# A change to a kernel

A Trainium2 kernel in raw Bass. Each change is traced through the code before it is run; then its result is given, and at the end why.

## The inputs

From the reference program:

~~~python
kernel_name = 'mk_lm_tower_d4_tok_ids1024_r4_df70fe'
~~~

The reference program's inputs, by name, type and shape:

~~~text
x: int32 [4, 512]
L0_tok_embeddings: float32 [8000, 256]
L0_attn_Wq: float32 [256, 256]
L0_attn_Wk: float32 [64, 256]
L0_attn_Wv: float32 [64, 256]
L0_attn_Wo: float32 [256, 256]
L0_attn_q_gamma: float32 [64]
L0_attn_k_gamma: float32 [64]
L0_ffn_norm1_w: float32 [256]
L0_ffn_w1: float32 [1024, 256]
L0_ffn_act_scale: float32 [1]
L0_ffn_act_bias: float32 [1]
L0_ffn_norm2_w: float32 [1024]
L0_ffn_w2: float32 [256, 1024]
L1_attn_Wq1: float32 [256, 256]
L1_attn_Wq2: float32 [256, 256]
L1_attn_Wk1: float32 [256, 256]
L1_attn_Wk2: float32 [256, 256]
L1_attn_Wv: float32 [256, 512]
L1_attn_Wc: float32 [512, 256]
L1_attn_lq1: float32 [16, 16]
L1_attn_lk1: float32 [16, 16]
L1_attn_lq2: float32 [16, 16]
L1_attn_lk2: float32 [16, 16]
L1_ffn_w_gate: float32 [768, 256]
L1_ffn_w_up: float32 [768, 256]
L1_ffn_w_down: float32 [256, 768]
L2_attn_Wq: float32 [256, 512]
L2_attn_Wkv: float32 [256, 1024]
L2_attn_Wo: float32 [512, 256]
L2_attn_bo: float32 [256]
L2_attn_rel_emb: float32 [32, 8]
L2_ffn_w_gate: float32 [704, 256]
L2_ffn_w_up: float32 [704, 256]
L2_ffn_w_down: float32 [256, 704]
L3_attn_Wq: float32 [256, 256]
L3_attn_bq: float32 [256]
L3_attn_Wk: float32 [256, 256]
L3_attn_bk: float32 [256]
L3_attn_Wv: float32 [256, 256]
L3_attn_bv: float32 [256]
L3_attn_Wo: float32 [256, 256]
L3_attn_bo: float32 [256]
L3_ffn_W_fc: float32 [1024, 256]
L3_ffn_ln_w: float32 [1024]
L3_ffn_ln_b: float32 [1024]
L3_ffn_W_proj: float32 [256, 1024]
~~~

## The kernel

This version passes the check below. Parts that the changes do not touch are left out, as marked.

~~~python
from contextlib import ExitStack
import numpy as np
import concourse.bass as bass
from concourse import mybir
F32 = mybir.dt.float32
BF16 = mybir.dt.bfloat16
I32 = mybir.dt.int32
ALU = mybir.AluOpType
ACT = mybir.ActivationFunctionType
AX = mybir.AxisListType
RMAX = bass.bass_isa.ReduceOp.max
RADD = bass.bass_isa.ReduceOp.add
P = 128
BATCH = 4
SEQ = 512
TOK = BATCH * SEQ
D = 256
KT = D // P
TPB = SEQ // P
NT = TOK // P
VOCAB = 8000
NEG = -1e30
# ... lines 23 to 25 left out
    def __init__(self, eng, sem, base=0):
        self.eng, self.sem, self.base, self.n = eng, sem, base, 0
# ... lines 28 to 31 left out
class Space:
    def __init__(self, nc, stack, tag):
        self.nc, self.stack, self.tag = nc, stack, tag
    def sb(self, name, shape, dt=F32):
        return self.stack.enter_context(self.nc.sbuf_tensor(f"{self.tag}_{name}", shape, dt))
    def ps(self, name, shape, dt=F32):
        return self.stack.enter_context(self.nc.psum_tensor(f"{self.tag}_{name}", shape, dt))
    used = []
    def sem(self, name):
        sem = self.stack.enter_context(self.nc.semaphore(f"{self.tag}_{name}"))
        Space.used.append(sem.num)
        return sem
# ... lines 44 to 54 left out
        def _(pool):
            for run in runs:
                pool.sem_clear(run)
def bcast(ap, axis, shape):
    return ap.unsqueeze(axis).to_broadcast(shape)
# ... lines 60 to 71 left out
        self.half = s.sb("ln_half", [P, NT])
# ... lines 73 to 95 left out
    def root(self, act):
        act.wait_ge(self.var_ready, 1)
        act.activation(self.std[:], self.var[:], ACT.Sqrt).then_inc(self.std_ready, 1)
    def tile(self, dve, out, h, i):
        one = bass.ds(i, 1)
        return dve.tensor_scalar(out, h[:, one, :].rearrange("p a d -> p (a d)"), self.mean[:, one],
                                 self.rstd[:, one], ALU.subtract, ALU.mult)
# ... lines 103 to 105 left out
        norm = Norm(s)
        xn = s.sb("xn", [P, TPB, D])
        xt = s.sb("xt", [P, KT, SEQ])
        parts = s.sb("parts", [P, 4, 3, SEQ], BF16)
# ... lines 110 to 113 left out
        normed, turned, xt_ready = s.sem("normed"), s.sem("turned"), s.sem("xt_ready")
# ... lines 115 to 117 left out
        v_done, v_copied, ready = s.sem("v_done"), s.sem("v_copied"), s.sem("loaded")
        heads_v, dv = w["heads_v"], w["dv"]
        nv = 384 if kind == "norm_rope" else heads_v * dv
        plain, rope, norm_rope = kind == "plain", kind == "rope", kind == "norm_rope"
        loads, mats = [], []
# ... lines 123 to 159 left out
        wv = weight("wv", w["wv"], [P, KT, nv])
# ... lines 161 to 184 left out
                def normalise(b, first):
                    if not first:
                        dve.wait_ge(turned, 2 * b)
                    for t in range(TPB):
                        ins = norm.tile(dve, xn[:, t, :], h, b * TPB + t)
                    ins.then_inc(normed, 1)
# ... lines 191 to 262 left out
                def take_x(b):
                    for k in range(KT):
                        act.wait_ge(turned, 2 * b + k + 1)
                        act.activation(xt[:, k, :], xt_ps[:, k, :], ACT.Copy).then_inc(xt_ready, 1)
# ... lines 267 to 330 left out
                def turn_x(b):
                    pe.wait_ge(normed, b + 1)
                    pe.wait_ge(xt_ready, 2 * b)
                    for k in range(KT):
                        for t in range(TPB):
                            ins = pe.transpose(xt_ps[:, k, t * P:(t + 1) * P], xn[:, t, k * P:(k + 1) * P],
                                               ident[:])
                        ins.then_inc(turned, 1)
# ... lines 339 to 380 left out
def attend(nc, tag, h, ident, ident_bf, ones, masks, v_all, q_dram, k_dram, w, a):
    U, d, dv, maps = a["units"], a["d"], a["dv"], a["maps"]
    heads = U // maps
    HD = heads * dv
    NCH = HD // P
    biased, shared = a.get("bias_table") is not None, a.get("shared", False)
    wide = d == 64
# ... lines 388 to 393 left out
    QB = [TPB - 1 - j for j in range(TPB)]
    NK = [len(key_tiles[qb]) * P for qb in QB]
    OFF = [sum(NK[:j]) for j in range(TPB)]
    SEEN = [(kb * P, P * (1 + max(qb for qb in range(TPB) if kb in key_tiles[qb]))) for kb in range(TPB)]
    KU = 1 if shared else U
# ... lines 399 to 406 left out
        probs = s.sb("probs", [P, sum(NK)])
        top = s.sb("top", [P, 2, TPB])
        pt = s.sb("pt", [P, TPB, SEQ])
# ... lines 410 to 412 left out
        inv = s.sb("inv", [P, 2, TPB])
# ... lines 414 to 417 left out
        wo = s.sb("wo", [P, NCH, D])
        s_ps = s.ps("s_ps", [P, TPB, SEQ])
        pt_ps = s.ps("pt_ps", [P, 2, SEQ])
        o_ps = s.ps("o_ps", [P, 2, SEQ])
# ... lines 422 to 425 left out
            bo = s.sb("bo", [1, D])
# ... lines 427 to 442 left out
        ready = s.sem("loaded")
        scored, maxed, exped, turned = s.sem("scored"), s.sem("maxed"), s.sem("exped"), s.sem("turned")
        copied = [s.sem("copied_even"), s.sem("copied_odd")]
        weighed, finished, chain = s.sem("weighed"), s.sem("finished"), s.sem("chain")
        o_turned, o_copied, y_done, y_added = s.sem("o_turned"), s.sem("o_copied"), s.sem("y_done"), s.sem("y_added")
        o_ready, v_ready, taken, backed = s.sem("o_ready"), s.sem("v_ready"), s.sem("taken"), s.sem("backed")
# ... lines 449 to 451 left out
        loads = [(wo[:], w["wo"])]
# ... lines 453 to 596 left out
                                if a["window"] and len(key_tiles[qb]) == 2:
# ... lines 598 to 760 left out
                def add(b):
                    for t in range(TPB):
                        dve.wait_ge(y_done, b * TPB + t + 1)
                        row = h[:, bass.ds(b * TPB + t, 1), :].rearrange("p a d -> p (a d)")
                        dve.tensor_tensor(row, row, s_ps[:, t, 0:D], ALU.add).then_inc(y_added, 1)
# ... lines 766 to 770 left out
def attend_turned(nc, tag, h, ident, ident_bf, ones, masks, v_all, q_dram, k_dram, m_dram, w, a):
    U, d, dv, maps = a["units"], a["d"], a["dv"], a["maps"]
    heads = U // maps
    HD = heads * dv
    NCH = HD // P
    E = dv + 1
    ROWS = 96
    GU, RING, LEAD = 8, a["ring"], 6
    GP = GU // 2
    PB = U // 2
    NP = BATCH * PB
    NG = BATCH * U // GU
    CL = a["pairs_together"]
    CU = 2 * CL
# ... lines 785 to 787 left out
    NB = CL + 2 if CL == 1 else 4
    OFF = (0, 512, 896, 1152)
    WIDE = 1280
# ... lines 791 to 794 left out
        pt = s.sb("pt", [P, NB, 2, WIDE])
        top = s.sb("top", [P, 2, GU * TPB])
        m_parts = s.sb("m_parts", [GU * TPB, 2, 2, P], BF16)
        o_t = s.sb("o_t", [P, SEQ])
        inv = s.sb("inv", [P, CU, TPB])
# ... lines 800 to 803 left out
        wo = s.sb("wo", [P, NCH, D])
        s_ps = s.ps("s_ps", [P, 4, SEQ])
        st_ps = s.ps("st_ps", [P, 2, SEQ])
        o_ps = s.ps("o_ps", [P, 2, SEQ])
        if w.get("bo") is not None:
            bo = s.sb("bo", [1, D])
# ... lines 810 to 823 left out
        ready, blank, ones_set = s.sem("loaded"), s.sem("blank"), s.sem("ones_set")
        scored, maxed, m_turned = s.sem("scored"), s.sem("maxed"), s.sem("m_turned")
        m_high, m_mid, m_out = s.sem("m_high"), s.sem("m_mid"), s.sem("m_out")
        st_done, exped, masked = s.sem("st_done"), s.sem("exped"), s.sem("masked")
        weighed, taken, backed = s.sem("weighed"), s.sem("taken"), s.sem("backed")
        finished, chain = s.sem("finished"), s.sem("chain")
        o_turned, o_copied, y_done, y_added = s.sem("o_turned"), s.sem("o_copied"), s.sem("y_done"), s.sem("y_added")
# ... lines 831 to 833 left out
        loads = [(wo[:], w["wo"])]
# ... lines 835 to 866 left out
        TURNS = NP + LEAD + 1 + (2 if CL == 2 else 1)
# ... lines 868 to 1031 left out
                def exponent(p, i):
                    n = 6 * p + i
                    if i == 0 and p >= NB:
                        act.wait_ge(weighed, (p - NB) // CL + 1)
                    act.wait_ge(st_done, n + 1)
                    lo, hi = ((0, 512), (512, 896), (896, 1280))[i // 2]
                    act.activation(pt[:, p % NB, i % 2, lo:hi], st_ps[:, n % 2, 0:hi - lo], ACT.Exp).then_inc(exped, 1)
# ... lines 1039 to 1156 left out
                def add(b):
                    for t in range(TPB):
                        dve.wait_ge(y_done, b * TPB + t + 1)
                        row = h[:, bass.ds(b * TPB + t, 1), :].rearrange("p a d -> p (a d)")
                        dve.tensor_tensor(row, row, s_ps[:, t, 0:D], ALU.add).then_inc(y_added, 1)
# ... lines 1162 to 1166 left out
def attend_wide(nc, tag, h, ident, ones, v_all, q_dram, k_dram, table, w, a):
    U, d, dv = a["units"], 64, 64
    HD = U * dv
    NCH = HD // P
    shared, window = a.get("shared", False), a["window"]
    RING = a["ring"]
    PB = U // 2
    NP = BATCH * PB
    EPT = TPB // PB
    KU = 1 if shared else 2
    PAIRS = ((0, 0), (1, 0), (2, 1))
    LARGE = 3e38
    keys = [list(range(max(0, qb - 1) if window else 0, qb + 1)) for qb in range(TPB)]
    NK = [len(k) * P for k in keys]
    rows = [[qb for qb in range(TPB) if kb in keys[qb]] for kb in range(TPB)]
    STEPS = ((3, 2), (1, 0)) if window else ((3,), (2,), (1, 0))
    GROUPS = ((0, 1), (2, 3)) if window else ((0,), (1,), (2, 3))
    NS = len(STEPS)
    N = 2 * NS
    OFF = [sum(NK[:qb]) for qb in range(TPB)]
    AT = [P * sum(len(r) for r in rows[:kb]) for kb in range(TPB)]
    WIDE = sum(NK)
    SPAN = table.shape[2]
    with ExitStack() as stack:
# ... lines 1191 to 1193 left out
        probs = s.sb("probs", [P, 4, WIDE])
        top = s.sb("top", [P, 2, 2, TPB])
        sums = s.sb("sums", [P, 4, 2, TPB])
        pt = s.sb("pt", [P, 2, 2, WIDE])
        o_t = s.sb("o_t", [P, SEQ])
        inv = s.sb("inv", [P, 2, TPB])
        o = s.sb("o", [P, 2, TPB, HD])
        ot = s.sb("ot", [P, HD])
        wo = s.sb("wo", [P, NCH, D])
        s_ps = s.ps("s_ps", [P, 3, SEQ])
        t_ps = s.ps("t_ps", [P, 2, SEQ])
        o_ps = s.ps("o_ps", [P, 2, SEQ])
        y_ps = s.ps("y_ps", [P, SEQ])
        if w.get("bo") is not None:
            bo = s.sb("bo", [1, D])
        stack_in = [s.sem(f"stack_in{r}") for r in range(RING)]
        ready, masked = s.sem("loaded"), s.sem("masked")
        scored, added, exped, turned = s.sem("scored"), s.sem("added"), s.sem("exped"), s.sem("turned")
        copied_act, copied_dve = s.sem("copied_act"), s.sem("copied_dve")
        weighed, taken, backed = s.sem("weighed"), s.sem("taken"), s.sem("backed")
        inverted, finished = s.sem("inverted"), s.sem("finished")
        o_turned, o_copied, y_done, y_added = s.sem("o_turned"), s.sem("o_copied"), s.sem("y_done"), s.sem("y_added")
        loads = [(wo[:], w["wo"])]
# ... lines 1217 to 1233 left out
        TURNS = NP + 3 + PB + 1
        with nc.Block() as block:
            @block.sync
            def _(sp):
                for p in range(NP):
                    if p >= RING:
                        sp.wait_ge(scored, N * (p - RING + 1))
                    for to, src in moves_of(p):
                        sp.dma_start(to, src).then_inc(stack_in[p % RING], 16)
# ... lines 1243 to 1338 left out
            def _(act):
                for to, src in loads:
                    act.dma_start(to, src).then_inc(ready, 16)
                def exponent(p, k):
# ... lines 1343 to 1346 left out
                    for qb in STEPS[k % NS]:
                        row = probs[:, (2 * p + u) % 4, OFF[qb]:OFF[qb] + NK[qb]]
                        act.activation(row, row, ACT.Exp, bias=top[:, p % 2, u, qb:qb + 1], scale=-1.0,
                                       accum_out=sums[:, p % 4, u, qb:qb + 1]).then_inc(exped, 1)
                def copy(p, k):
                    n, u = N * p + k, k // NS
                    kb = GROUPS[k % NS]
                    width = P * sum(len(rows[x]) for x in kb)
# ... lines 1355 to 1364 left out
                def copy_output(i):
                    act.wait_ge(o_turned, i + 1)
                    if i >= 1:
                        act.wait_ge(y_done, i)
                    act.activation(ot[:], y_ps[:, 0:HD], ACT.Copy).then_inc(o_copied, 1)
# ... lines 1370 to 1382 left out
            def _(dve):
                def add(p, k):
                    n, u = N * p + k, k // NS
                    if n == 0 and window:
                        dve.wait_ge(masked, 3)
                    if k % NS == 0 and 2 * p + u >= 4:
                        dve.wait_ge(turned, N * (p - 2) + NS * (u + 1))
                    if k == 0 and p >= 2:
                        dve.wait_ge(exped, 8 * (p - 1))
                    dve.wait_ge(scored, n + 1)
                    at = 0
                    for qb in STEPS[k % NS]:
                        head = 0 if table.shape[1] == 1 else p % PB * 2 + u
                        ins = dve.tensor_tensor_reduce(
                            out=probs[:, (2 * p + u) % 4, OFF[qb]:OFF[qb] + NK[qb]], in0=s_ps[:, n % 3, at:at + NK[qb]],
                            in1=table[:, head, SPAN - NK[qb]:SPAN], scale=-1.0, scalar=LARGE, op0=ALU.add, op1=ALU.min,
                            accum_out=top[:, p % 2, u, qb:qb + 1])
                        at += NK[qb]
                    ins.then_inc(added, 1)
                def copy(p, k):
                    n, u = N * p + k, k // NS
                    kb = GROUPS[k % NS]
                    width = P * sum(len(rows[x]) for x in kb)
                    if k == 1 and p >= 2:
                        dve.wait_ge(weighed, p - 1)
                    dve.wait_ge(turned, n + 1)
                    dve.tensor_copy(pt[:, p % 2, u, AT[kb[0]]:AT[kb[0]] + width],
                                    t_ps[:, n % 2, 0:width]).then_inc(copied_dve, 1)
                def finish(p):
                    b = p // PB
                    dve.wait_ge(exped, 8 * (p + 1))
                    if p >= 1:
                        dve.wait_ge(finished, p)
                    dve.reciprocal(inv[:], sums[:, p % 4]).then_inc(inverted, 1)
                    dve.wait_ge(inverted, p + 1)
                    dve.wait_ge(backed, p + 1)
                    if p % PB == 0 and b >= 2:
                        dve.wait_ge(o_turned, TPB * (b - 1))
                    dve.tensor_tensor(
                        o[:, b % 2, :, p % PB * P:(p % PB + 1) * P].rearrange("p q (u e) -> p q u e", u=2),
                        o_ps[:, p % 2, :].rearrange("p (q u e) -> p q u e", q=TPB, u=2),
                        bcast(inv[:].rearrange("p u q -> p q u"), 3, [P, TPB, 2, dv]), ALU.mult).then_inc(finished, 1)
                def add_output(i):
                    dve.wait_ge(y_done, i + 1)
                    dve.tensor_tensor(h[:, i, :], h[:, i, :], y_ps[:, 0:D], ALU.add).then_inc(y_added, 1)
                for t in range(TURNS):
                    for k in range(N):
                        if t < NP:
                            add(t, k)
                        if 0 <= t - 1 < NP and k % 2 == 1:
                            copy(t - 1, k)
                        if k == NS and 0 <= t - 3 < NP:
                            finish(t - 3)
                        if k == NS - 1 and len(output_of(t)) == 2:
# ... lines 1437 to 1442 stand in the diff
    return eng.tensor_scalar(out, wf, -1.0, None, ALU.max)
def ffn0(nc, h, ident_bf, a):
    H = 1024
    HT = H // P
    with ExitStack() as stack:
        s = Space(nc, stack, "f0")
        norm = Norm(s)
        w1f, w2f = s.sb("w1f", [P, KT, H]), s.sb("w2f", [P, HT, D])
        w1q, w2q = s.sb("w1q", [P, KT, H], BF16), s.sb("w2q", [P, HT, D], BF16)
        n1, n2, affine = s.sb("n1", [P, D]), s.sb("n2", [P, H]), s.sb("affine", [P, 2])
        sums, total = s.sb("sums", [P, 2]), s.sb("total", [P, 2])
        wscale, wback = s.sb("wscale", [P, 2]), s.sb("wback", [P, 2])
        ms, ms_std, ms_rstd = s.sb("ms", [P, NT]), s.sb("ms_std", [P, NT]), s.sb("ms_rstd", [P, NT])
        xn, xm, xq = s.sb("xn", [P, D]), s.sb("xm", [P, D]), s.sb("xq", [P, D], BF16)
        xt, hidden, sq = s.sb("xt", [P, KT, P], BF16), s.sb("hidden", [P, H]), s.sb("sq", [P, H])
        act_h = s.sb("act_h", [P, H])
        weighed, hm, squares = s.sb("weighed", [P, H]), s.sb("hm", [P, H]), s.sb("squares", [P, H])
        hq, ht = s.sb("hq", [P, H], BF16), s.sb("ht", [P, HT, P], BF16)
        top, fac = s.sb("top", [P, 2]), s.sb("fac", [P, 2])
        relu_scale, y_scale = s.sb("relu_scale", [P, 1]), s.sb("y_scale", [P, 1])
        hss, hms, hstd, hrstd = (s.sb("hss", [P, 1]), s.sb("hms", [P, 1]), s.sb("hstd", [P, 1]),
                                 s.sb("hrstd", [P, 1]))
        x_ps = s.ps("x_ps", [P, 2 * SEQ], BF16)
        f_ps, h_ps, y_ps = s.ps("f_ps", [P, H]), s.ps("h_ps", [P, H], BF16), s.ps("y_ps", [P, SEQ])
        ready, w_chain, summed, totalled = s.sem("loaded"), s.sem("w_chain"), s.sem("summed"), s.sem("totalled")
        front_chain, back_chain, cut_w = s.sem("front_chain"), s.sem("back_chain"), s.sem("cut_w")
        xq_ready, x_turned, xt_ready, f_done = (s.sem("xq_ready"), s.sem("x_turned"), s.sem("xt_ready"),
# ... lines 1470 to 1474 left out
        hq_ready, h_turned, ht_ready, y_done, added = (s.sem("hq_ready"), s.sem("h_turned"), s.sem("ht_ready"),
                                                       s.sem("y_done"), s.sem("added"))
# ... lines 1477 to 1480 left out
        with nc.Block() as block:
            @block.sync
            def _(sp):
                for t, n in ((w1f, "L0_w1"), (w2f, "L0_w2"), (n1, "L0_norm1_w"), (n2, "L0_norm2_w"),
                             (affine, "L0_act")):
                    sp.dma_start(t[:], a[n]).then_inc(ready, 16)
            @block.gpsimd
            def _(pool):
                pool.wait_ge(summed, 2)
                pool.partition_all_reduce(total[:], sums[:], P, RADD).then_inc(totalled, 1)
                pool.wait_ge(w_chain, SCALED)
                to_ternary(pool, Chain(pool, w2_chain), w2f[:], wscale[:, 1:2], w2q[:]).then_inc(cut_w2, 1)
            @block.vector
            def _(dve):
# ... lines 1495 to 1502 left out
                dve.wait_ge(ready, 16 * 5)
# ... lines 1504 to 1548 left out
                def add(i):
                    dve.wait_ge(y_done, i + 1)
                    row = h[:, bass.ds(i, 1), :].rearrange("p a d -> p (a d)")
                    dve.scalar_tensor_tensor(out=row, in0=y_ps[:, 0:D], scalar=y_scale[:], in1=row,
                                             op0=ALU.mult, op1=ALU.add).then_inc(added, 1)
                    dve.wait_ge(added, i + 1)
                def turn(i, first, mid, late):
                    if first:
                        front(i)
                    if mid:
                        middle(i - 1, late)
                    elif late:
                        add(i - 2)
                three_tiles(dve, turn)
            @block.scalar
            def _(act):
# ... lines 1565 to 1567 left out
                def turn_x(i):
                    act.wait_ge(x_turned, i + 1)
                    act.activation(xt[:].rearrange("p k t -> p (k t)"), x_ps[:, 0:KT * P],
                                   ACT.Copy).then_inc(xt_ready, 1)
                def activate(i):
# ... lines 1573 to 1582 left out
                    act.activation(act_h[:], sq[:], ACT.Identity, bias=affine[:, 1:2],
                                   scale=affine[:, 0:1]).then_inc(act_ready, 1)
# ... lines 1585 to 1638 left out
def ffn1(nc, h, ident, a):
    HID = 768
    IT = HID // P
    BLOCK = 32
    NW = 3
    FLAT = IT * D
    with ExitStack() as stack:
        s = Space(nc, stack, "f1")
        norm = Norm(s)
# ... lines 1648 to 1655 left out
        xn = pool_a[:].rearrange("p (t d) -> p t d", d=D)
        cut_o = [x[:, 0:IT * SEQ].rearrange("p (i t) -> p i t", t=SEQ) for x in (pool_a, pool_b)]
        xs, xt = s.sb("xs", [P, TPB, D]), s.sb("xt", [P, KT, SEQ])
        tops, tops2 = s.sb("tops", [P, 2, IT * BATCH]), s.sb("tops2", [P, 2, IT])
        top, alltop = s.sb("top", [P, 5]), s.sb("alltop", [P, 5])
        scale, inv = s.sb("scale", [P, 5]), s.sb("inv", [P, 5])
        f_ps, t_ps, y_ps = s.ps("f_ps", [P, 4, SEQ]), s.ps("t_ps", [P, 2, SEQ]), s.ps("y_ps", [P, 2, SEQ])
# ... lines 1663 to 1675 left out
        X, UP, GATE, GATED, O = range(5)
        with nc.Block() as block:
            @block.sync
            def _(sp):
                for n, name in enumerate(("gate", "up", "down")):
                    sp.dma_start(raw[n], a["L1_w" + name].rearrange("p a b -> p (a b)")).then_inc(ready, 16)
# ... lines 1682 to 1881 left out
def ffn2(nc, h, ident, a):
    HID = 704
    IT = (HID + P - 1) // P
    LAST = HID - (IT - 1) * P
    BIG = 1536
# ... lines 1887 to 1917 left out
            def _(sp):
                sp.wait_ge(blank, 2)
                for t, n in ((rg, "L2_wgate"), (ru, "L2_wup")):
                    sp.dma_start(t[:, 0:IT - 1, :], a[n][0:(IT - 1) * P, :].rearrange(
                        "(o p) d -> p o d", p=P)).then_inc(ready, 16)
                    sp.dma_start(t[0:LAST, IT - 1, :], a[n][(IT - 1) * P:HID, :]).then_inc(ready, 16)
                sp.dma_start(rd[:], a["L2_wdown"].rearrange("(o p) d -> p o d", p=P)).then_inc(ready, 16)
            @block.gpsimd
            def _(pool):
                for t in (rg, ru):
                    pool.memset(t[:, IT - 1, :], 0.0).then_inc(blank, 1)
# ... lines 1929 to 1968 left out
                def normalise(i):
                    if i >= 2:
                        act.wait_ge(x_turned, i - 1)
                    act.activation(both[:, i % 2, HID:HID + D], h[:, i, :], ACT.Identity, bias=less[:, i:i + 1],
                                   scale=norm.rstd[:, i:i + 1]).then_inc(xn_ready, 1)
# ... lines 1974 to 2048 left out
def ffn3(nc, h, ident, a):
    H = 1024
    HT = H // P
    with ExitStack() as stack:
# ... lines 2053 to 2076 left out
        with nc.Block() as block:
            @block.sync
            def _(sp):
                for t, n in ((w1, "L3_wfc"), (w2, "L3_wproj"), (ln, "L3_ln")):
                    sp.dma_start(t[:], a[n]).then_inc(ready, 16)
            @block.gpsimd
            def _(pool):
                pool.wait_ge(summed, 2)
                pool.partition_all_reduce(total[:], sums[:], P, RADD).then_inc(totalled, 1)
                pool.wait_ge(w_chain, SCALED)
                to_ternary(pool, Chain(pool, w2_chain), w2[:], wscale[:, 1:2], w2[:]).then_inc(cut_w2, 1)
# ... lines 2088 to 2118 left out
                def weigh(i):
                    dve.wait_ge(h_turned, 2 * i + 2)
                    for k in range(4, HT):
                        dve.tensor_scalar(ht[:, k, :], h_ps[:, 1, (k - 4) * P:(k - 3) * P], ln[:, 0, k:k + 1],
                                          ln[:, 1, k:k + 1], ALU.mult, ALU.add).then_inc(ht_dve, 1)
                def add(i):
                    dve.wait_ge(y_done, i + 1)
                    row = h[:, bass.ds(i, 1), :].rearrange("p a d -> p (a d)")
                    dve.tensor_tensor(row, row, y_ps[:, 0:D], ALU.add).then_inc(added, 1)
# ... lines 2128 to 2138 left out
            def _(act):
                norm.root(act)
                def turn_x(i):
                    act.wait_ge(x_turned, i + 1)
                    act.activation(xt[:].rearrange("p k t -> p (k t)"), x_ps[:, 0:KT * P],
                                   ACT.Copy).then_inc(xt_ready, 1)
# ... lines 2145 to 2148 left out
                def root(i):
                    act.wait_ge(var_ready, i + 1)
                    act.activation(std[:], var[:], ACT.Sqrt).then_inc(std_ready, 1)
                def weigh(i):
                    act.wait_ge(h_turned, 2 * i + 1)
                    for k in range(4):
                        act.activation(ht[:, k, :], h_ps[:, 0, k * P:(k + 1) * P], ACT.Identity,
                                       bias=ln[:, 1, k:k + 1], scale=ln[:, 0, k:k + 1]).then_inc(ht_act, 1)
# ... lines 2157 to 2204 left out
def embed(nc, h, ident, ident_bf, ones, masks, gathered, ids, table):
    with ExitStack() as stack:
# ... lines 2207 to 2211 left out
        row = s.sb("row", [P, NT], I32)
        ids_in, rows_ready = s.sem("ids_in"), s.sem("rows_ready")
        chain, zeroed = s.sem("chain"), s.sem("zeroed")
        with nc.Block() as block:
            @block.sync
            def _(sp):
                sp.dma_start(idx[:], ids).then_inc(ids_in, 16)
            @block.vector
            def _(dve):
# ... lines 2221 to 2226 left out
                dve.tensor_copy(row[:], low[:]).then_inc(rows_ready, 1)
                dve.wait_ge(gathered, 16 * NT)
# ... lines 2229 to 2233 left out
            def _(pool):
                pool.memset(ident[:], 0.0).then_inc(zeroed, 1)
                pool.memset(masks[:], 0.0).then_inc(zeroed, 1)
                pool.wait_ge(zeroed, 2)
                pool.affine_select(out=ident[:], in_=ident[:], compare_op=ALU.not_equal, fill=1.0, base=0,
                                   pattern=[[-1, P]], channel_multiplier=1).then_inc(zeroed, 1)
                pool.affine_select(out=masks[:, 0, :], in_=masks[:, 0, :], compare_op=ALU.is_ge, fill=NEG, base=0,
                                   pattern=[[-1, P]], channel_multiplier=1)
                pool.affine_select(out=masks[:, 1, :], in_=masks[:, 1, :], compare_op=ALU.is_ge, fill=NEG, base=0,
                                   pattern=[[1, P]], channel_multiplier=-1).then_inc(zeroed, 1)
                pool.wait_ge(rows_ready, 1)
                for i in range(NT):
                    pool.indirect_dma_start(
                        out=h[:, i, :], out_offset=None, in_=table[:, :],
                        in_offset=bass.IndirectOffsetOnAxis(ap=row[:, i:i + 1], axis=0)).then_inc(gathered, 16)
def program(nc, a, out):
    Space.used.clear()
    with ExitStack() as stack:
        h = stack.enter_context(nc.sbuf_tensor("h", [P, NT, D], F32))
        ident = stack.enter_context(nc.sbuf_tensor("ident", [P, P], F32))
# ... lines 2254 to 2256 left out
        stored = stack.enter_context(nc.semaphore("out_stored"))
        gathered = stack.enter_context(nc.semaphore("gathered"))
        embed(nc, h, ident, ident_bf, ones, masks, gathered, a["x"], a["L0_tok_embeddings"])
        def parts(name, rows):
            return nc.dram_tensor(name, (3, rows, TOK), BF16, kind="Internal").ap()
        def attention(tag, kind, heads_v, dv, q, k, w1, w2, cfg):
            with ExitStack() as st:
                v_all = st.enter_context(nc.sbuf_tensor(f"{tag}_v", [P, NT, heads_v, dv + 1], F32))
                project_heads(nc, tag + "p", h, ident, ones, v_all, q[0], k[0],
                              dict(w1, heads_v=heads_v, dv=dv), kind)
                if cfg.get("bias") is not None:
                    attend_wide(nc, tag + "a", h, ident, ones, v_all, q[0], k[0], cfg["bias"], w2, cfg)
                elif cfg.get("pairs_together"):
                    groups = BATCH * cfg["units"] // 8
                    m_dram = nc.dram_tensor(tag + "_m", (2, groups, 8 * SEQ), BF16, kind="Internal").ap()
                    attend_turned(nc, tag + "a", h, ident, ident_bf, ones, masks, v_all, q, k, m_dram, w2,
                                  dict(cfg, dv=dv))
                else:
                    attend(nc, tag + "a", h, ident, ident_bf, ones, masks, v_all, q, k, w2, dict(cfg, dv=dv))
        q, k = parts("q0", D), parts("k0", 64)
        with nc.sbuf_tensor("window_mask", [P, 1, 2 * P], F32) as mask:
            attention("l0", "norm_rope", 1, 64, [q], [k],
                      dict(cos=a["rope0_cos"], sin=a["rope0_sin"], gamma=a["L0_gamma"], wv=a["L0_wqkv"]),
                      dict(wo=a["L0_wo"]), dict(units=4, window=True, shared=True, bias=mask, ring=4))
        ffn0(nc, h, ident_bf, a)
        q = [parts("q11", D), parts("q12", D)]
        k = [parts("k11", D), parts("k12", D)]
        attention("l1", "plain", 16, 32, q, k,
                  dict(mats=[(a["L1_wq1"], D, 0.25, q[0]), (a["L1_wk1"], D, 1.0, k[0]),
                             (a["L1_wq2"], D, 0.25, q[1]), (a["L1_wk2"], D, 1.0, k[1])], wv=a["L1_wv"]),
                  dict(wo=a["L1_wc"], lam=[a[f"L1_attn_{n}"].rearrange("(o h) e -> o (h e)", o=1).to_broadcast(
                      [P, 256]) for n in ("lq1", "lk1", "lq2", "lk2")],
                      lambda_init=0.8 - 0.6 * float(np.exp(-0.3))),
                  dict(units=32, d=16, maps=2, pairs_together=1, ring=4))
# ... lines 2291 to 2304 stand in the diff
                  dict(mats=[(a["L3_wq"], 0.25, q), (a["L3_wk"], 1.0, k)], bias=a["L3_bqk"],
                       cos=a["rope3_cos"], sin=a["rope3_sin"], wv=a["L3_wv"], bv=a["L3_bv"]),
                  dict(wo=a["L3_wo"], bo=a["L3_bo"]),
                  dict(units=16, d=16, maps=1, split_heads=True, pairs_together=2, ring=4))
        ffn3(nc, h, ident, a)
        with nc.Block() as block:
            @block.sync
            def _(sp):
                sp.dma_start(out.rearrange("b (t p) d -> p (b t) d", p=P), h[:]).then_inc(stored, 16)
                sp.wait_ge(stored, 16)
BIAS_LEN = SEQ + P
def relative_bias(nc, rel_emb, onehot, bias_dram, table):
    HEADS = 8
    with ExitStack() as stack:
        s = Space(nc, stack, "rel")
        e = s.sb("e", [32, HEADS])
        oh = s.sb("oh", [32, SEQ])
        rows = s.sb("rows", [HEADS, BIAS_LEN])
        flipped = s.sb("flipped", [P, HEADS, SEQ])
        flip = s.sb("flip", [P, P])
        ps = s.ps("ps", [HEADS, SEQ])
        t_ps = s.ps("t_ps", [P, 2, SEQ])
        ready, done, copied, stored = s.sem("loaded"), s.sem("done"), s.sem("copied"), s.sem("stored")
        spread, flip_made, turned, taken = s.sem("spread"), s.sem("flip_made"), s.sem("turned"), s.sem("taken")
        with nc.Block() as block:
            @block.sync
            def _(sp):
                sp.dma_start(e[:], rel_emb).then_inc(ready, 16)
                sp.dma_start(oh[:], onehot).then_inc(ready, 16)
                sp.wait_ge(copied, 2)
                sp.dma_start(bias_dram, rows[:]).then_inc(stored, 16)
                sp.wait_ge(stored, 16)
                sp.dma_start(flipped[:], bass.AP(tensor=bias_dram.tensor, offset=0,
                                                 ap=[[1, P], [BIAS_LEN, HEADS], [1, SEQ]])).then_inc(spread, 16)
            @block.gpsimd
            def _(pool):
                pool.memset(flip[:], 0.0).then_inc(flip_made, 1)
                pool.wait_ge(flip_made, 1)
                pool.affine_select(out=flip[:], in_=flip[:], compare_op=ALU.not_equal, fill=1.0, base=1 - P,
                                   pattern=[[1, P]], channel_multiplier=1).then_inc(flip_made, 1)
            @block.tensor
            def _(pe):
                pe.wait_ge(ready, 32)
                pe.matmul(ps[:], e[:], oh[:], start=True, stop=True).then_inc(done, 1)
                pe.wait_ge(flip_made, 2)
                pe.wait_ge(spread, 16)
                for n in range(HEADS):
                    if n >= 2:
                        pe.wait_ge(taken, n - 1)
                    pe.matmul(t_ps[:, n % 2, :], flip[:], flipped[:, n, :], start=True, stop=True).then_inc(turned, 1)
            @block.vector
            def _(dve):
                dve.memset(rows[:, SEQ:BIAS_LEN], NEG).then_inc(copied, 1)
                dve.wait_ge(done, 1)
                dve.tensor_copy(rows[:, 0:SEQ], ps[:]).then_inc(copied, 1)
                for n in range(HEADS):
                    dve.wait_ge(turned, n + 1)
                    dve.tensor_copy(table[:, n, :], t_ps[:, n % 2, :]).then_inc(taken, 1)
# ... lines 2363 to 2436 left out
~~~

## The check

Each version is built for the chip and then run in the instruction-level simulator with its race detector on. The run must end, and the outputs must be finite and agree with the reference within bounds. A version can fail by a data race, a semaphore race, a deadlock, NaN or inf, wrong values, a read of memory that it has not written, or a refusal by the build. The simulator fills memory that was never written with NaN and refuses most reads of bytes that still belong to an earlier tile.

## Change 1, to the kernel above

~~~diff
--- before.py
+++ after.py
@@ -1437,6 +1437,342 @@
                             add_output(output_of(t)[0])
                     if output_of(t):
                         add_output(output_of(t)[-1])
+def project_rows(nc, tag, h, ident, v_all, q_all, k_all, w):
+    with ExitStack() as stack:
+        s = Space(nc, stack, tag)
+        norm = Norm(s)
+        xn = s.sb("xn", [P, 2, TPB, D])
+        xt = s.sb("xt", [P, 2, KT, SEQ])
+        wq, wk, wv = (s.sb(n, [P, KT, 2 * D]) for n in ("wq", "wk", "wv"))
+        x_ps = s.ps("x_ps", [P, KT, SEQ])
+        p_ps = s.ps("p_ps", [P, 6, SEQ])
+        ready, normed, turned, xt_ready = s.sem("loaded"), s.sem("normed"), s.sem("turned"), s.sem("xt_ready")
+        made, kept_act, kept_dve = s.sem("made"), s.sem("kept_act"), s.sem("kept_dve")
+        PER = 12
+        def product_of(n):
+            b, f = n // PER, n % PER
+            if f < 4:
+                return q_all[:, b * TPB + f, :], w["q_scale"]
+            if f < 8:
+                return k_all[:, b * TPB + f - 4, :], 1.0
+            return v_all[:, b * TPB + f - 8].rearrange("p h e -> p (h e)"), 1.0
+        with nc.Block() as block:
+            @block.sync
+            def _(sp):
+                for t, src in ((wq, w["wq"]), (wk, w["wk"]), (wv, w["wv"])):
+                    sp.dma_start(t[:], src).then_inc(ready, 16)
+            @block.vector
+            def _(dve):
+                norm.statistics(dve, h)
+                def normalise(b):
+                    if b >= 2:
+                        dve.wait_ge(turned, 2 * (b - 1))
+                    for t in range(TPB):
+                        ins = norm.tile(dve, xn[:, b % 2, t, :], h, b * TPB + t)
+                    ins.then_inc(normed, 1)
+                normalise(0)
+                for n in range(BATCH * PER):
+                    if n % PER == 1 and n // PER + 1 < BATCH:
+                        normalise(n // PER + 1)
+                    if n % 2 == 1:
+                        to, scale = product_of(n)
+                        dve.wait_ge(made, n + 1)
+                        dve.tensor_scalar(to, p_ps[:, n % 6, :], scale, None, ALU.mult).then_inc(kept_dve, 1)
+            @block.scalar
+            def _(act):
+                norm.root(act)
+                def take_x(b):
+                    for k in range(KT):
+                        act.wait_ge(turned, 2 * b + k + 1)
+                        act.activation(xt[:, b % 2, k, :], x_ps[:, k, :], ACT.Copy).then_inc(xt_ready, 1)
+                take_x(0)
+                for n in range(BATCH * PER):
+                    if n % 2 == 0:
+                        to, scale = product_of(n)
+                        act.wait_ge(made, n + 1)
+                        act.activation(to, p_ps[:, n % 6, :], ACT.Copy, scale=scale).then_inc(kept_act, 1)
+                    if n % PER == 6 and n // PER + 1 < BATCH:
+                        take_x(n // PER + 1)
+            @block.tensor
+            def _(pe):
+                def turn_x(b):
+                    pe.wait_ge(normed, b + 1)
+                    if b >= 1:
+                        pe.wait_ge(xt_ready, 2 * b)
+                    for k in range(KT):
+                        for t in range(TPB):
+                            ins = pe.transpose(x_ps[:, k, t * P:(t + 1) * P], xn[:, b % 2, t, k * P:(k + 1) * P],
+                                               ident[:])
+                        ins.then_inc(turned, 1)
+                turn_x(0)
+                pe.wait_ge(ready, 48)
+                for n in range(BATCH * PER):
+                    b, f = n // PER, n % PER
+                    if f == 0:
+                        pe.wait_ge(xt_ready, 2 * b + 2)
+                    if n >= 6:
+                        pe.wait_ge(kept_act if n % 2 == 0 else kept_dve, (n - 6) // 2 + 1)
+                    for k in range(KT):
+                        if f < 8:
+                            m = (wq if f < 4 else wk)[:, k, f % 4 * P:(f % 4 + 1) * P]
+                            ins = pe.matmul(p_ps[:, n % 6, :], m, xt[:, b % 2, k, :], start=(k == 0), stop=(k == KT - 1))
+                        else:
+                            ins = pe.matmul(p_ps[:, n % 6, :], xt[:, b % 2, k, (f - 8) * P:(f - 7) * P], wv[:, k, :],
+                                            start=(k == 0), stop=(k == KT - 1))
+                    ins.then_inc(made, 1)
+                    if f == 5 and b + 1 < BATCH:
+                        turn_x(b + 1)
+def attend_rows(nc, tag, h, ident, v_all, q_all, k_all, table, w, a):
+    U, d, dv = a["units"], 64, 64
+    NCH = U * dv // P
+    shared, window = a.get("shared", False), a["window"]
+    PB = U // 2
+    NP = BATCH * PB
+    EPT = TPB // PB
+    LARGE = 3e38
+    keys = [list(range(max(0, qb - 1) if window else 0, qb + 1)) for qb in range(TPB)]
+    NK = [len(k) * P for k in keys]
+    rows = [[qb for qb in range(TPB) if kb in keys[qb]] for kb in range(TPB)]
+    STEPS = ((3, 2), (1, 0)) if window else ((3,), (2,), (1, 0))
+    GROUPS = ((0, 1), (2, 3)) if window else ((0,), (1,), (2, 3))
+    NS = len(STEPS)
+    N = 2 * NS
+    OFF = [sum(NK[:qb]) for qb in range(TPB)]
+    AT = [P * sum(len(r) for r in rows[:kb]) for kb in range(TPB)]
+    WIDE = sum(NK)
+    SPAN = table.shape[2]
+    WEIGH = NS - 2
+    output_at = {}
+    for b in range(BATCH):
+        for q in range(TPB):
+            output_at[(b * PB + PB + 2 + q // EPT) * NS + q % EPT * (NS - 1)] = b * TPB + q
+    TURNS = max(output_at) // NS + 1
+    score_no, output_no = {}, {}
+    for t in range(TURNS):
+        for j in range(NS):
+            for k in (2 * j, 2 * j + 1):
+                if t < NP:
+                    score_no[t, k] = len(score_no) + len(output_no)
+            if t * NS + j in output_at:
+                output_no[output_at[t * NS + j]] = len(score_no) + len(output_no)
+    with ExitStack() as stack:
+        s = Space(nc, stack, tag)
+        probs = s.sb("probs", [P, 4, WIDE])
+        top = s.sb("top", [P, 2, 2, TPB])
+        sums = s.sb("sums", [P, 4, 2, TPB])
+        pt = s.sb("pt", [P, 2, 2, WIDE])
+        inv = s.sb("inv", [P, 2, TPB, 2])
+        spread = s.sb("spread", [P, 2, SEQ])
+        wo = s.sb("wo", [P, NCH, D])
+        s_ps = s.ps("s_ps", [P, 4, SEQ])
+        t_ps = s.ps("t_ps", [P, 2, SEQ])
+        o_ps = s.ps("o_ps", [P, 2, SEQ])
+        has_bo = w.get("bo") is not None
+        if has_bo:
+            bo = s.sb("bo", [P, D])
+        ready, masked, h_ready = s.sem("loaded"), s.sem("masked"), s.sem("h_ready")
+        scored, y_done, taken = s.sem("scored"), s.sem("y_done"), s.sem("taken")
+        exped, turned = s.sem("exped"), s.sem("turned")
+        copied_act, copied_dve = s.sem("copied_act"), s.sem("copied_dve")
+        weighed, inverted, finished = s.sem("weighed"), s.sem("inverted"), s.sem("finished")
+        loads = [(wo[:], w["wo"])]
+        if has_bo:
+            loads.append((bo[:], w["bo"]))
+        def on_act(k):
+            return k % 2 == 0
+        ACT_COPIES, DVE_COPIES = NS + 1, NS
+        def copies(p, k):
+            return p * ACT_COPIES + k // 2 + 1 if on_act(k) else p * DVE_COPIES + k // 2 + 1
+        with nc.Block() as block:
+            @block.sync
+            def _(sp):
+                for to, src in loads:
+                    sp.dma_start(to, src).then_inc(ready, 16)
+            @block.gpsimd
+            def _(pool):
+                if window:
+                    pool.memset(table[:], 0.0).then_inc(masked, 1)
+                    pool.wait_ge(masked, 1)
+                    pool.affine_select(out=table[:, 0, :], in_=table[:, 0, :], compare_op=ALU.is_ge, fill=NEG, base=0,
+                                       pattern=[[1, SPAN]], channel_multiplier=-1).then_inc(masked, 1)
+                    pool.wait_ge(masked, 2)
+                    pool.affine_select(out=table[:, 0, :], in_=table[:, 0, :], compare_op=ALU.is_ge, fill=NEG, base=P,
+                                       pattern=[[-1, SPAN]], channel_multiplier=1).then_inc(masked, 1)
+                if has_bo:
+                    pool.wait_ge(ready, 16 * len(loads))
+                    for i in range(NT):
+                        pool.tensor_tensor(h[:, i, :], h[:, i, :], bo[:], ALU.add).then_inc(h_ready, 1)
+            @block.tensor
+            def _(pe):
+                def score(p, k):
+                    n, u = score_no[p, k], k % 2
+                    if n >= 4:
+                        pe.wait_ge(taken, n - 3)
+                    at = 0
+                    half = slice(u * d, (u + 1) * d)
+                    for qb in STEPS[k // 2]:
+                        ins = pe.matmul(s_ps[:, n % 4, at:at + NK[qb]], q_all[half, p, qb * P:(qb + 1) * P],
+                                        k_all[half, p // PB if shared else p,
+                                              keys[qb][0] * P:keys[qb][0] * P + NK[qb]],
+                                        start=(at == 0), stop=True, skip_group_check=True)
+                        at += NK[qb]
+                    ins.then_inc(scored, 1)
+                def bank(p, k):
+                    n = (N + 1) * p + k
+                    if n >= 2:
+                        q, x = divmod(n - 2, N + 1)
+                        pe.wait_ge(copied_act if on_act(x) else copied_dve, copies(q, x))
+                    return n % 2
+                def turn(p, k):
+                    u = k // NS
+                    if k == 0:
+                        pe.wait_ge(exped, 8 * (p + 1))
+                    slot = bank(p, k)
+                    at = 0
+                    for kb in GROUPS[k % NS]:
+                        for qb in rows[kb]:
+                            lo = OFF[qb] + (kb - keys[qb][0]) * P
+                            ins = pe.transpose(t_ps[:, slot, at:at + P], probs[:, (2 * p + u) % 4, lo:lo + P], ident[:])
+                            at += P
+                    ins.then_inc(turned, 1)
+                def turn_sums(p):
+                    pe.wait_ge(inverted, p + 1)
+                    slot = bank(p, N)
+                    for qb in range(TPB):
+                        ins = pe.transpose(t_ps[:, slot, qb * P:(qb + 1) * P],
+                                           bcast(inv[:, p % 2, qb, :], 2, [P, 2, dv]), ident[:])
+                    ins.then_inc(turned, 1)
+                def weigh(p):
+                    pe.wait_ge(copied_act, copies(p, N - 2))
+                    pe.wait_ge(copied_dve, copies(p, N - 1))
+                    if p >= 2:
+                        pe.wait_ge(finished, p - 1)
+                    for kb in range(TPB):
+                        for u in range(2):
+                            head = 0 if shared else p % PB * 2 + u
+                            n = len(rows[kb]) * P
+                            ins = pe.matmul(
+                                o_ps[u * dv:(u + 1) * dv, p % 2, rows[kb][0] * P:rows[kb][0] * P + n],
+                                v_all[:, p // PB * TPB + kb, head, :], pt[:, p % 2, u, AT[kb]:AT[kb] + n],
+                                start=(kb == 0), stop=(kb == TPB - 1), skip_group_check=True)
+                    ins.then_inc(weighed, 1)
+                def output(i):
+                    n, b, q = output_no[i], i // TPB, i % TPB
+                    if i == 0:
+                        pe.wait_ge(ready, 16 * len(loads))
+                    if q == 0:
+                        pe.wait_ge(finished, PB * (b + 1))
+                    pe.wait_ge(taken, n - 3)
+                    for c in range(NCH):
+                        ins = pe.matmul(s_ps[:, n % 4, 0:D], q_all[:, b * PB + c, q * P:(q + 1) * P], wo[:, c, :],
+                                        start=(c == 0), stop=(c == NCH - 1))
+                    ins.then_inc(y_done, 1)
+                for t in range(TURNS):
+                    for j in range(NS):
+                        if t < NP:
+                            score(t, 2 * j)
+                            score(t, 2 * j + 1)
+                        if 0 <= t - 1 < NP:
+                            turn(t - 1, 2 * j)
+                            turn(t - 1, 2 * j + 1)
+                        if j == WEIGH and 0 <= t - 2 < NP:
+                            weigh(t - 2)
+                        if t * NS + j in output_at:
+                            output(output_at[t * NS + j])
+                    if 0 <= t - 1 < NP:
+                        turn_sums(t - 1)
+            @block.scalar
+            def _(act):
+                def exponent(p, k):
+                    u = k % 2
+                    act.wait_ge(taken, score_no[p, k] + 1)
+                    if k == 0 and p >= 4:
+                        act.wait_ge(inverted, p - 3)
+                    for qb in STEPS[k // 2]:
+                        row = probs[:, (2 * p + u) % 4, OFF[qb]:OFF[qb] + NK[qb]]
+                        act.activation(row, row, ACT.Exp, bias=top[:, p % 2, u, qb:qb + 1], scale=-1.0,
+                                       accum_out=sums[:, p % 4, u, qb:qb + 1]).then_inc(exped, 1)
+                def copy(p, k):
+                    u = k // NS
+                    kb = GROUPS[k % NS]
+                    width = P * sum(len(rows[x]) for x in kb)
+                    if k == 0 and p >= 2:
+                        act.wait_ge(weighed, p - 1)
+                    act.wait_ge(turned, (N + 1) * p + k + 1)
+                    act.activation(pt[:, p % 2, u, AT[kb[0]]:AT[kb[0]] + width], t_ps[:, ((N + 1) * p + k) % 2, 0:width],
+                                   ACT.Copy).then_inc(copied_act, 1)
+                def copy_sums(p):
+                    if p >= 2:
+                        act.wait_ge(finished, p - 1)
+                    act.wait_ge(turned, (N + 1) * (p + 1))
+                    act.activation(spread[:, p % 2, :], t_ps[:, ((N + 1) * p + N) % 2, :], ACT.Copy).then_inc(copied_act, 1)
+                for t in range(TURNS):
+                    for j in range(NS):
+                        if t < NP:
+                            exponent(t, 2 * j)
+                        if 0 <= t - 1 < NP:
+                            copy(t - 1, 2 * j)
+                        if t < NP:
+                            exponent(t, 2 * j + 1)
+                    if 0 <= t - 1 < NP:
+                        copy_sums(t - 1)
+            @block.vector
+            def _(dve):
+                def add(p, k):
+                    n, u = score_no[p, k], k % 2
+                    if p == 0 and k == 0 and window:
+                        dve.wait_ge(masked, 3)
+                    if k == 0 and p >= 2:
+                        dve.wait_ge(turned, (N + 1) * (p - 1))
+                        dve.wait_ge(exped, 8 * (p - 1))
+                    dve.wait_ge(scored, 2 * NS * p + k + 1)
+                    at = 0
+                    for qb in STEPS[k // 2]:
+                        head = 0 if table.shape[1] == 1 else p % PB * 2 + u
+                        ins = dve.tensor_tensor_reduce(
+                            out=probs[:, (2 * p + u) % 4, OFF[qb]:OFF[qb] + NK[qb]], in0=s_ps[:, n % 4, at:at + NK[qb]],
+                            in1=table[:, head, SPAN - NK[qb]:SPAN], scale=-1.0, scalar=LARGE, op0=ALU.add, op1=ALU.min,
+                            accum_out=top[:, p % 2, u, qb:qb + 1])
+                        at += NK[qb]
+                    ins.then_inc(taken, 1)
+                def copy(p, k):
+                    u = k // NS
+                    kb = GROUPS[k % NS]
+                    width = P * sum(len(rows[x]) for x in kb)
+                    if k == 1 and p >= 2:
+                        dve.wait_ge(weighed, p - 1)
+                    dve.wait_ge(turned, (N + 1) * p + k + 1)
+                    dve.tensor_copy(pt[:, p % 2, u, AT[kb[0]]:AT[kb[0]] + width],
+                                    t_ps[:, ((N + 1) * p + k) % 2, 0:width]).then_inc(copied_dve, 1)
+                def invert(p):
+                    dve.wait_ge(exped, 8 * (p + 1))
+                    if p >= 2:
+                        dve.wait_ge(turned, (N + 1) * (p - 1))
+                    dve.reciprocal(inv[:, p % 2].rearrange("p q u -> p u q"), sums[:, p % 4]).then_inc(inverted, 1)
+                def finish(p):
+                    dve.wait_ge(weighed, p + 1)
+                    dve.wait_ge(copied_act, copies(p, N))
+                    dve.tensor_tensor(q_all[:, p, :], o_ps[:, p % 2, :], spread[:, p % 2, :],
+                                      ALU.mult).then_inc(finished, 1)
+                def add_output(i):
+                    n = output_no[i]
+                    if has_bo:
+                        dve.wait_ge(h_ready, i + 1)
+                    dve.wait_ge(y_done, i + 1)
+                    dve.tensor_tensor(h[:, i, :], h[:, i, :], s_ps[:, n % 4, 0:D], ALU.add).then_inc(taken, 1)
+                for t in range(TURNS):
+                    for j in range(NS):
+                        if t < NP:
+                            add(t, 2 * j)
+                            add(t, 2 * j + 1)
+                        if 0 <= t - 1 < NP:
+                            copy(t - 1, 2 * j + 1)
+                        if j == 0 and 0 <= t - 1 < NP:
+                            invert(t - 1)
+                        if j == NS - 1 and 0 <= t - 2 < NP:
+                            finish(t - 2)
+                        if t * NS + j in output_at:
+                            add_output(output_at[t * NS + j])
 def to_ternary(eng, c, wf, scale, out):
     c(eng.tensor_scalar(wf, wf, scale, MAGIC, ALU.mult, ALU.add))
     c(eng.tensor_scalar(wf, wf, -MAGIC, 1.0, ALU.add, ALU.min))
@@ -2291,14 +2627,16 @@
         clear_semaphores(nc)
         ffn1(nc, h, ident, a)
         clear_semaphores(nc)
-        q, k = parts("q2", 512), parts("k2", 512)
         bias_dram = nc.dram_tensor("bias_rows", (8, BIAS_LEN), F32, kind="Internal").ap()
         with nc.sbuf_tensor("bias_table", [P, 8, SEQ], F32) as table:
             relative_bias(nc, a["L2_attn_rel_emb"], a["bucket_onehot"], bias_dram, table)
-            attention("l2", "plain", 8, 64, [q], [k],
-                      dict(mats=[(a["L2_wq"], 512, 0.125, q), (a["L2_wk"], 512, 1.0, k)], wv=a["L2_wv"]),
-                      dict(wo=a["L2_wo"], bo=a["L2_bo"]),
-                      dict(units=8, window=False, bias=table, ring=5))
+            with nc.sbuf_tensor("l2_v", [P, NT, 8, 64], F32) as v_all, \
+                    nc.sbuf_tensor("l2_q", [P, NT, SEQ], F32) as q_all, \
+                    nc.sbuf_tensor("l2_k", [P, NT, SEQ], F32) as k_all:
+                project_rows(nc, "l2p", h, ident, v_all, q_all, k_all,
+                             dict(wq=a["L2_wq"], wk=a["L2_wk"], wv=a["L2_wv"], q_scale=0.125))
+                attend_rows(nc, "l2a", h, ident, v_all, q_all, k_all, table,
+                            dict(wo=a["L2_wo"], bo=a["L2_bo"].to_broadcast([P, D])), dict(units=8, window=False))
         ffn2(nc, h, ident, a)
         q, k = parts("q3", D), parts("k3", D)
         attention("l3", "rope", 16, 16, [q], [k],
~~~

### Trace

1. The hunks in order.
 - Hunk 1 adds `project_rows`: `xn`, `xt`, `wq`/`wk`/`wv`, `x_ps` (2 banks), `p_ps` (6 banks), seven semaphores plus those of `Norm`.
 - It also adds `attend_rows`: `probs`, `top`, `sums`, `pt`, `inv`, `spread`, `wo`, `bo`, `s_ps` (4 banks), `t_ps` (2), `o_ps` (2), and 14 semaphores.
 - Hunk 2 replaces layer 2's DRAM `parts` and `attention` with SBUF `l2_v`, `l2_q`, `l2_k`; `bo` becomes a broadcast `[P, D]` source.

2. Space. `h` and the table take 16 KiB each and the three new tensors 32 KiB each, so 128 KiB. `attend_rows` adds `probs` and `pt` at 20 KiB each, `spread` 4, `wo` 4, `bo` 1: about 177 KiB, well below the roughly 208 KiB usable. PSUM is 2+6 and 4+2+2 banks, exactly 8 each time.

3. Projection shapes. For f < 4, `m` is [128, 128] and `xt` [128, 512], giving 128 channels by 512 tokens in `q_all[:, b * TPB + f, :]`. With PB = 4 the score's `p` equals b*4 + pair, the same index. For f >= 8 the product is tokens by 512, matching `p h e` with 8*64. The weight layout in DRAM for q and k is in left-out lines; `wv` is used as [P, KT, nv] in both versions.

4. Does `p_ps` get overwritten early? n = 6 waits `kept_act` >= 1 (product 0); n = 7 waits `kept_dve` >= 1 (product 1); n = 47 waits `kept_dve` >= 21, product 41. Since 6 and 12 are even, parity and bank agree, and no reader shares the bank being written.

5. `xn`: `normalise(2)` waits `turned` >= 2, which `turn_x(0)` gives. `xt`: `take_x(2)` waits `turned` >= 5, which PE raises after batch 1's f = 5, and hence after all batch 0 matmuls, since matmuls complete in program order. `x_ps`: `turn_x(b)` waits `xt_ready` >= 2b. Cycle? `turn_x(1)` after n = 5 needs `normed` 2, issued by DVE at n = 1 with no wait. ACT reaches `take_x(1)` after product 6, whose bank needs only product 0. No cycle. The internals of `norm.statistics` are left out.

6. Constants of attention with `window=False`: NS = 3, N = 6, NK = 128, 256, 384, 512; OFF = 0, 128, 384, 768; AT = 0, 512, 896, 1152; NP = 16, EPT = 1. `output_at` keys are 3(4b+6+q): turns 6 to 21, all distinct, so TURNS = 22. PE and DVE both handle scores 2j, 2j+1, then the output, which is the numbering order of `score_no` and `output_no`. `taken` therefore reaches n+1 exactly at item n.

7. `s_ps`: item n waits `taken` >= n-3, so item n-4 was read. The two halves use row tiles at partitions 0 and 64. Could they hit one bank together? The Trainium skill's PSUM page forbids different row tiles in one bank at once; n and n+1 take different banks, and reuse passes through `taken`. In step (1, 0) the second matmul has start=False over columns 256 to 384, whose bits the first cleared, so it overwrites. Correct.

8. `probs` and `top`: `add(2,0)` waits `turned` >= 7 and `exped` >= 8, all uses of p = 0. `exponent(4,0)` waits `inverted` >= 1 before refilling `sums` slot 0. `exponent` waits its own `taken`. `scored` is 6p+k+1, and outputs do not raise it.

9. `t_ps`: seven uses per pair. n = 7p+k waits for n-2. For (1,0), n = 7 and divmod(5,7) = (0,5), so `copied_dve` >= 3; (1,1) gives (0,6), `copied_act` >= 4. ACT makes copies 0, 2, 4, 6 and DVE 1, 3, 5, so both counts match. Slots 7p+k mod 2 are the same in `turn` and both copies.

10. `pt`: copies k = 0 and k = 1 of p wait `weighed` >= p-1, the weigh of p-2. `weigh(p)` waits `copied_act` 4p+3 and `copied_dve` 3p+3, every copy of that pair. Group 2 writes 896 to 1280, kb = 2 then kb = 3, as AT reads it. In `o_ps`, kb = 0 starts all 512 columns for each half; u = 0 covers quadrants 0 and 1, u = 1 quadrants 2 and 3, so neither start clears the other's bits. Later kb accumulate on columns kb*128 onward.

11. `inv`: `invert(p)` waits `exped` 8(p+1), and for p >= 2 `turned` >= 7(p-1), past `turn_sums(p-2)`. `turn_sums` passes `bcast(inv[:, p % 2, qb, :], 2, [P, 2, dv])`: 128 partitions, 2*64 columns with a zero step. Values come out as partition u*64+e holding 1/sum of head u for each token, aligned with `o_ps`. Is a 3-D, zero-step stationary operand legal? It steps dim 0 by one partition row, as the SBUF page requires, and a repeated read writes nothing. Whether the builder's transpose accepts three dims against a [128, 128] output is not printed; this stays a residual refusal risk.

12. `spread`: `copy_sums(p)` waits `finished` >= p-1 and `finish(p)` waits `copied_act` 4p+4. `finish` overwrites `q_all[:, p, :]` after `weighed` p+1, which follows all scores of p on PE. `output(0)` at turn 6 waits `finished` >= 4, met by `finish(3)` at turn 5. One PSUM input per DVE instruction throughout.

13. Middle-turn cycle, t = 5. PE scores (5,0) and (5,1), then turns (4,0) after `exped` 40, finished by ACT in turn 4. Turn (4,2) needs ACT's copy (4,0), behind `exponent(5,0)`, which needs DVE `add(5,0)`; that needs `turned` >= 28, PE's `turn_sums(3)` at the end of turn 4. That needed `invert(3)` in DVE's turn 4, j = 0. Copy (4,0) needs `weighed` >= 3, `weigh(2)` in PE turn 4. `finish(3)` needs `weigh(3)` at PE's j = 1, before DVE's j = 2. Everything points backward. In turns 16 to 21, outputs only wait on earlier `taken` and on `finished` 16, raised at turn 17 before output 12 at turn 18.

14. `h`: Pool adds `bo` per tile after `ready` 32, which is both loads in full, and `add_output(i)` waits `h_ready` i+1. No other engine touches `h` in this block, and Pool uses only SBUF. `bo` broadcast over partitions is a repeated source, which DMA allows. Dropping the ones column of `v_all` is matched by `accum_out` sums. The 0.125 scale is kept through `q_scale` on both engines, since q products fall on n of both parities.

15. Semaphore reuse between functions rests on left-out lines. The printed new functions wait only on counts of one engine's increments or on full DMA totals. Weighing: no race, cycle or wrong index appears. The riskiest new access is the broadcast transpose of `inv`, ordered by `pe.wait_ge(inverted, p + 1)` and legal as far as the printed rules reach; the in-place `q_all` write is closed by `dve.wait_ge(weighed, p + 1)`. The forecast is a pass, with a builder refusal the main alternative.

Verdict before the run: it passes the check (chance of passing: 86 in 100).

### Result

The version was refused by the build.

~~~text
AssertionError: matmul: the stationary operand (lhsT) lowers to [[16, 128], [1, 2], [0, 64]], which must be a [K, M] pattern with exactly one free dimension (got 3 dims including the partition dim); slice or rearrange lhsT so its free dims merge (the compiler back end: "RHS AP can only have one free dimension")
  line 2638, in program: attend_rows(nc, "l2a", h, ident, v_all, q_all, k_all, table,
  line 1605, in attend_rows: @block.tensor
  line 1683, in _: turn_sums(t - 1)
  line 1642, in turn_sums: ins = pe.transpose(t_ps[:, slot, qb * P:(qb + 1) * P],
~~~

## Trying a fix

Step 11 left this refusal open. The 16 is the partition step of `inv` (2*4*2 elements); `[1, 2]` and `[0, 64]` are the two free dims of `bcast(inv[:, p % 2, qb, :], 2, [P, 2, dv])`, which cannot merge. Storing every repeated value in `inv` leaves one free dim.

~~~diff
--- before.py
+++ after.py
@@ -1562,5 +1562,5 @@
         sums = s.sb("sums", [P, 4, 2, TPB])
         pt = s.sb("pt", [P, 2, 2, WIDE])
-        inv = s.sb("inv", [P, 2, TPB, 2])
+        inv = s.sb("inv", [P, 2, TPB, P])
         spread = s.sb("spread", [P, 2, SEQ])
         wo = s.sb("wo", [P, NCH, D])
@@ -1641,5 +1641,5 @@
                     for qb in range(TPB):
                         ins = pe.transpose(t_ps[:, slot, qb * P:(qb + 1) * P],
-                                           bcast(inv[:, p % 2, qb, :], 2, [P, 2, dv]), ident[:])
+                                           inv[:, p % 2, qb, :], ident[:])
                     ins.then_inc(turned, 1)
                 def weigh(p):
@@ -1749,5 +1749,6 @@
                     if p >= 2:
                         dve.wait_ge(turned, (N + 1) * (p - 1))
-                    dve.reciprocal(inv[:, p % 2].rearrange("p q u -> p u q"), sums[:, p % 4]).then_inc(inverted, 1)
+                    dve.reciprocal(inv[:, p % 2].rearrange("p q (u e) -> p u q e", u=2),
+                                   bcast(sums[:, p % 4], 3, [P, 2, TPB, dv])).then_inc(inverted, 1)
                 def finish(p):
                     dve.wait_ge(weighed, p + 1)
~~~

Each transpose now takes 128 contiguous columns of `inv`, with the same values, and both `inverted` and `turned` waits still cover the slot. `inv` grows from 64 bytes to 4 KiB per partition, so the block needs about 181 KiB. The new risk is `reciprocal` with three free dims and a broadcast source; a four-dim broadcast already works in `attend_wide`. A fault that the refusal hid may still show, but a pass is likelier. Chance of passing: 84 in 100.

The patched version passed the check.

The run confirms that the build accepts the one-run operand and a `reciprocal` with a broadcast source, and that the values stay within bounds; the patched version was not run on a chip. The patch cures the fault for the check, adds no wait and keeps the change whole. It gives up 4 KiB per partition less the old 64 bytes, and `reciprocal` now writes 512 values per partition instead of 8.

## Why change 1 failed

Two free dimensions whose counts both exceed 1 merge only when the outer step equals inner step times inner count; here 0·64 = 0, not 1. The builder's message supplies the rule that a stationary operand has a single free dimension. The TensorE page's `in.T @ identity` makes the first input of a transpose that operand. Before the change, layer 2 ran `attend_wide`, whose printed lines give its broadcast of `inv` to `dve.tensor_tensor`; its TensorE code is left out.

On a chip. The build refuses this version, so no program exists and nothing reaches a chip.

The trace in hindsight. Step 11 reached the place and let it go. It asked whether "a 3-D, zero-step stationary operand" is legal, then answered with the rule that dim 0 steps one partition row and with the harmlessness of a repeated read. Neither bears on how many free dimensions a stationary operand may have. The open half became "a residual refusal risk", and step 15 called the access "legal as far as the printed rules reach".

The other printed transposes in the change, of `xn` and `probs`, pass slices with a single free run. They gave no precedent for a broadcast as the stationary operand.

Step 1 also miscounts: it gives `attend_rows` 14 semaphores, but the printed code makes 13, which has no bearing on the result. Counts on which the ordering in steps 6, 9 and 13 rests hold on recount: `copies(0, 5)` is 3, `copies(0, 6)` is 4, `add(5,0)` waits for 28, and the outputs fall in turns 6 to 21. The trace named no second fault, and the patched version showed none in the check.

To carry over. When a change feeds a broadcast or multi-dimensional view to a transpose, or to a matmul without a perf mode, as the stationary operand, write out its step and count pairs and check that the free dimensions merge into one; a zero step inside a nonzero step never does when both counts exceed 1.
